# A change to a kernel

A Trainium2 kernel in raw Bass. Each change is traced through the code before it is run; then its result is given, and at the end why.

## The inputs

From the reference program:

~~~python
kernel_name = 'mk_seq_postln_d2_jaxref_r4_2edb25'
~~~

The reference program's inputs, by name, type and shape:

~~~text
L0_attn_x: float32 [2, 2048, 256]
L0_attn_qkv_w: float32 [768, 256]
L0_attn_qkv_b: float32 [768]
L0_attn_proj_w: float32 [256, 256]
L0_attn_proj_b: float32 [256]
L0_ffn_Wq: float32 [256, 256]
L0_ffn_routers: float32 [255, 256]
L0_ffn_leaf_keys: float32 [256, 256]
L0_ffn_leaf_values: float32 [256, 256]
L0_ffn_Wout_w: float32 [256, 256]
L0_ffn_Wout_b: float32 [256]
L1_attn_w_attn: float32 [256, 768]
L1_attn_w_proj: float32 [256, 256]
L1_attn_embk: float32 [256, 16]
L1_attn_embv: float32 [256, 16]
L1_ffn_Win: float32 [256, 64]
L1_ffn_bin_: float32 [64]
L1_ffn_W1: float32 [64, 16]
L1_ffn_b1: float32 [64, 16]
L1_ffn_W2: float32 [64, 16]
L1_ffn_b2: float32 [64]
L1_ffn_Wout: float32 [64, 256]
L1_ffn_bout: float32 [256]
~~~

## The kernel

This version passes the check below. Parts that the changes do not touch are left out, as marked.

~~~python
from contextlib import ExitStack
import concourse.bass as bass
from concourse import mybir
ALU = mybir.AluOpType
ACT = mybir.ActivationFunctionType
AX_X = mybir.AxisListType.X
F32 = mybir.dt.float32
BF16 = mybir.dt.bfloat16
P = 128
B, N, C = 2, 2048, 256
H, D = 16, 16
TOKENS = B * N
TILES = TOKENS // P
BT = N // P
QUAD = 4
NQUAD = H // QUAD
PASSES = B * NQUAD
DP = 32
BLK = 512
UNITS = N // BLK
SPLIT_Q = (0, 0, 1, 1, 0, 2)
SPLIT_K = (0, 1, 0, 1, 2, 0)
SROWS = len(SPLIT_Q) * D
NODES, LEAVES, DEPTH = 255, 256, 8
FM, FI = 64, 16
EPS = 1e-5
MAXPOS = 256
class Chain:
    def __init__(self, eng, sem):
        self.eng, self.sem, self.base, self.n = eng, sem, 1, 0
        eng.sem_inc(sem, 1)
    def turn(self, it, per):
        self.base, self.n = self.start + it * per, 0
    def enter(self):
        self.start = self.base + self.n
    def leave(self, turns, per):
        assert self.n == per, (self.n, per)
        self.base, self.n = self.start + turns * per, 0
    def did(self, ins):
        ins.then_inc(self.sem, 1)
        self.n += 1
    def settle(self, passed=None):
        if passed is not None:
            wait_apart(self.eng, self.sem, self.base + self.n, passed)
        else:
            self.eng.wait_ge(self.sem, self.base + self.n)
    def step(self, ins):
        self.did(ins)
        self.settle()
def wait_apart(eng, sem, value, passed):
# ... lines 51 to 275 stand in the diff
    if g < 4:
        base, step = (HALF, 4) if high else (0, 4)
        return slice(base + g, base + HALF, step)
    base = 32 if high else HALF
    return slice(base + g - 4, base + 32, 2)
def full_attention_stage(nc, sem, pre, ident, AO, QKS, VS, finished):
    item_ready, item_taken = sem(pre + "item_ready"), sem(pre + "item_taken")
    max_ready, m_loaded, dve_chain = sem(pre + "max_ready"), sem(pre + "m_loaded"), sem(pre + "dve_chain")
    st_ready, exp_done, pv_done = sem(pre + "st_ready"), sem(pre + "exp_done"), sem(pre + "pv_done")
    o_copied, o_inverse, set_up = sem(pre + "o_copied"), sem(pre + "o_inverse"), sem(pre + "set_up")
    q_loaded = [sem(pre + f"q_loaded{i}") for i in range(4)]
    k_loaded = [sem(pre + f"k_loaded{i}") for i in range(2)]
    v_loaded = [sem(pre + f"v_loaded{i}") for i in range(2)]
    PARTS = len(SPLIT_Q)
    S_TILES, ST_BANKS, PTS = 2, 3, 4
    units = [(quad, b, I) for quad in range(NQUAD) for b in range(B) for I in range(UNITS)]
    NU, NS = len(units), len(units) * BT
    def unit_scores(u):
        return [("s", u, t, (p, ch)) for t in range(4) for p in range(2) for ch in range(N // BLK)]
    per_step = len(unit_scores(0)) // BT
# ... lines 296 to 299 left out
    for s in range(NS):
        u, j = s // BT, s % BT
# ... lines 302 to 304 left out
        if u + 1 < NU and j == BT - LEAD_STEPS + 1:
# ... lines 306 to 310 left out
    with ExitStack() as c:
        sb = lambda name, shape, dt=F32: c.enter_context(nc.sbuf_tensor(pre + name, shape, dt))
        ps = lambda name, shape: c.enter_context(nc.psum_tensor(pre + name, shape, F32))
        KS = [sb(f"KS{i}", [P, QUAD, N], BF16) for i in range(2)]
        QS = [sb(f"QS{i}", [P, QUAD, BLK], BF16) for i in range(4)]
        V = [sb(f"V{i}", [P, BT, QUAD * DP]) for i in range(2)]
        PT = [sb(f"PT{i}", [P, QUAD, BLK]) for i in range(PTS)]
        OT = [sb(f"OT{i}", [P, BLK]) for i in range(2)]
        MX = [sb(f"MX{i}", [P, 16, 4]) for i in range(2)]
        NEG, NHI, NLO = sb("NEG", [P, 16]), sb("NHI", [P, 16], BF16), sb("NLO", [P, 16], BF16)
        MR, MT, REC = sb("MR", [P, 16]), sb("MT", [16, 2, P], BF16), sb("REC", [P, 4, QUAD])
        pS = [ps(f"pS{i}", [P, 2, 512]) for i in range(S_TILES)]
        pST = [ps(f"pST{i}", [P, 512]) for i in range(ST_BANKS)]
        pO = ps("pO", [P, 512])
        block = c.enter_context(nc.Block())
        @block.sync
        def _(sp):
            def load_queries(u):
                quad, b, I = units[u]
                if u >= 4:
                    sp.wait_ge(st_ready, QUAD * BT * (u - 3))
                for high in range(2):
                    for g in range(PARTS):
                        feats = slice((quad * QUAD + 2 * high) * D, (quad * QUAD + 2 * high + 2) * D)
                        part = QKS[b, 0, SPLIT_Q[g], feats, I * BLK:(I + 1) * BLK]
                        sp.dma_start(QS[u % 4][stack_slice(g, high), 2 * high:2 * high + 2, :],
                                     part.rearrange("(h d) t -> d h t", d=D)).then_inc(q_loaded[u % 4], 16)
            def load_keys(pair):
                quad, b = pair // B, pair % B
                if pair >= 2:
                    sp.wait_ge(st_ready, QUAD * BT * UNITS * (pair - 1))
                for high in range(2):
                    for g in range(PARTS):
                        feats = slice((quad * QUAD + 2 * high) * D, (quad * QUAD + 2 * high + 2) * D)
                        sp.dma_start(KS[pair % 2][stack_slice(g, high), 2 * high:2 * high + 2, :],
                                     QKS[b, 1, SPLIT_K[g], feats, :].rearrange("(h d) t -> d h t", d=D)).then_inc(k_loaded[pair % 2], 16)
            def load_values(pair):
                quad, b = pair // B, pair % B
                if pair >= 2:
                    sp.wait_ge(pv_done, BT * UNITS * (pair - 1))
                sp.dma_start(V[pair % 2][:, :, :], VS[b, quad, :, :, :]).then_inc(v_loaded[pair % 2], 16)
            def store_rows(u):
                sp.wait_ge(item_taken, number[("m", u, 0, 0)] + 1)
                for high in range(2):
                    for part in range(2):
                        row = part if high else SROWS + part
                        sp.dma_start(QS[u % 4][row:row + 1, 2 * high:2 * high + 2, :], MT[8 * high:8 * high + 8, part, :]).then_inc(m_loaded, 16)
# ... lines 358 to 382 left out
        def _(pe):
            pe.wait_ge(set_up, 8)
            def do_item(item):
# ... lines 386 to 390 left out
                if kind == "s":
                    p, chunk = k
                    if t == 0 and k == (0, 0):
                        pe.wait_ge(q_loaded[u % 4], 32 * PARTS * (u // 4 + 1))
                        pe.wait_ge(k_loaded[pair % 2], 32 * PARTS * (pair // 2 + 1))
# ... lines 396 to 459 left out
        def _(dve):
            ch = Chain(dve, dve_chain)
            def do_item(item):
# ... lines 463 to 466 left out
                if kind == "s":
                    p, chunk = k
                    part = MX[u % 2][:, :, :].rearrange("p (e r t) c -> p e r t c", e=2, r=2)[:, :, p, t, chunk:chunk + 1]
# ... lines 470 to 481 left out
                else:
# ... lines 483 to 488 left out
                    dst = AO[:, tile0:tile0 + 4, quad * QUAD * D:(quad + 1) * QUAD * D].rearrange("p t (h d) -> p t h d", h=QUAD)
# ... lines 490 to 507 left out
def relative_attention_stage(nc, sem, pre, ident, AO, QKS, VS, RS, PS, src, finished):
# ... lines 509 to 511 left out
    o_copied, o_inverse, dve_chain = sem(pre + "o_copied"), sem(pre + "o_inverse"), sem(pre + "dve_chain")
# ... lines 513 to 523 left out
    NU = len(units)
# ... lines 525 to 565 left out
    with ExitStack() as c:
        sb = lambda name, shape, dt=F32: c.enter_context(nc.sbuf_tensor(pre + name, shape, dt))
        ps = lambda name, shape: c.enter_context(nc.psum_tensor(pre + name, shape, F32))
# ... lines 569 to 573 left out
        BD = [sb(f"BD{i}", [P, QUAD, BAND]) for i in range(8)]
        REL = [sb(f"REL{i}", [P, QUAD, MAXPOS]) for i in range(4)]
        OT = [sb(f"OT{i}", [P, BLK]) for i in range(2)]
        MX = [sb(f"MX{i}", [P, QUAD, 5]) for i in range(2)]
# ... lines 578 to 580 left out
        EK, EV, EKL, EVL = sb("EK", [P, 2, D]), sb("EV", [P, 2, D]), sb("EKL", [P, D]), sb("EVL", [P, D])
# ... lines 582 to 591 left out
        def _(sp):
            def load_queries(u):
# ... lines 594 to 596 left out
                for g in range(len(SPLIT_Q)):
                    part = QKS[b, 0, SPLIT_Q[g], quad * QUAD * D:(quad + 1) * QUAD * D, I * BLK:(I + 1) * BLK]
                    sp.dma_start(QS[u % 4][g * D:(g + 1) * D, :, :], part.rearrange("(h d) t -> d h t", d=D)).then_inc(q_loaded[u % 4], 16)
            def load_keys(pair):
# ... lines 601 to 603 left out
                for g in range(len(SPLIT_K)):
                    part = QKS[b, 1, SPLIT_K[g], quad * QUAD * D:(quad + 1) * QUAD * D, :]
# ... lines 606 to 663 left out
            for p in range(-2, NU):
# ... lines 665 to 672 left out
                probs, bias = -1 <= p < NU - 1, p < NU - 2
# ... lines 674 to 704 left out
        def _(pe):
# ... lines 706 to 742 left out
            def scores(s, hh):
# ... lines 744 to 749 left out
                for h in (2 * hh, 2 * hh + 1):
# ... lines 751 to 753 left out
                    for t in range(lo, f0):
                        g = 4 * u + t
                        if kind == "rel":
                            if hh == 0 and h == 0 and j == 0:
                                pe.wait_ge(p_loaded[g % 4], 16 * (g // 4 + 1))
                            part = REL[g % 4][:, h, j * P:(j + 1) * P]
                        else:
# ... lines 761 to 763 left out
                            part = BD[g % 8][:, h, c0:c0 + P]
# ... lines 765 to 879 left out
TPI = 8
# ... lines 881 to 904 left out
def project_stage(nc, sem, pre, ident, X, AO, w_dram, bias_dram, kept=None):
    xs_ready, xt_ready, xt_copied = sem(pre + "xs_ready"), sem(pre + "xt_ready"), sem(pre + "xt_copied")
# ... lines 907 to 909 left out
    loaded, stats_done, root_done, dve_chain = sem(pre + "loaded"), sem(pre + "stats_done"), sem(pre + "root_done"), sem(pre + "dve_chain")
    tile_done = sem(pre + "tile_done")
    TURNS = TILES // TPI
    if kept is not None:
        x_there = sem(pre + "x_there")
        x_back = [sem(pre + f"x_back{i}") for i in range(TURNS)]
    with ExitStack() as c:
        sb = lambda name, shape, dt=F32: c.enter_context(nc.sbuf_tensor(pre + name, shape, dt))
        ps = lambda name, shape: c.enter_context(nc.psum_tensor(pre + name, shape, F32))
        W = sb("W", [P, 2, C])
        BIAS = sb("BIAS", [P, C]) if bias_dram is not None else None
        XS = [sb(f"XS{i}", [P, C]) for i in range(2)]
        xT = [sb(f"xT{i}", [P, 2, P]) for i in range(2)]
# ... lines 923 to 927 left out
        n_loads = 1 + (BIAS is not None)
# ... lines 929 to 940 left out
        def _(pool):
            if BIAS is not None:
                pool.wait_ge(loaded, 16 * n_loads)
                with pool.Fori(0, TILES) as n:
                    xt = X[:, bass.ds(n, 1), :].rearrange("p o c -> p (o c)")
# ... lines 946 to 964 left out
        def _(pe):
# ... lines 966 to 968 left out
            with pe.Fori(0, TURNS) as it:
                def turn(m):
                    n = it * TPI + m
                    pe.wait_ge(xt_copied, n + 1)
                    pe.wait_ge(xs_ready, n + 1)
                    for k in range(2):
                        ins = nc.tensor.transpose(pX[m % 2][:, k * P:(k + 1) * P], XS[m % 2][:, k * P:(k + 1) * P], ident[:, :])
                    ins.then_inc(xt_ready, 1)
# ... lines 977 to 987 left out
        def _(dve):
# ... lines 989 to 992 left out
            PER = 2 * TPI + 1
            with dve.Fori(0, TURNS) as it:
# ... lines 995 to 998 left out
                for m in range(TPI):
# ... lines 1000 to 1003 left out
                    xt = X[:, bass.ds(n, 1), :].rearrange("p o c -> p (o c)")
# ... lines 1005 to 1014 left out
def tree_stage(nc, sem, pre, ident, X, src):
    xs_ready, xt_ready, xt_copied = sem(pre + "xs_ready"), sem(pre + "xt_ready"), sem(pre + "xt_copied")
# ... lines 1017 to 1021 left out
    loaded, stats_done, root_done, dve_chain = sem(pre + "loaded"), sem(pre + "stats_done"), sem(pre + "root_done"), sem(pre + "dve_chain")
    tile_done, weights_made, weights_copied = sem(pre + "tile_done"), sem(pre + "weights_made"), sem(pre + "weights_copied")
    TURNS = TILES // TPI
    with ExitStack() as c:
        sb = lambda name, shape, dt=F32: c.enter_context(nc.sbuf_tensor(pre + name, shape, dt))
        ps = lambda name, shape: c.enter_context(nc.psum_tensor(pre + name, shape, F32))
        WQ, RT, LT, WO = sb("WQ", [P, 2, C]), sb("RT", [P, 2, NODES]), sb("LT", [P, 2, LEAVES]), sb("WO", [P, 2, C])
        WG, WL = sb("WG", [P, 2, LEAVES]), sb("WL", [P, 2, C])
        BIAS = sb("BIAS", [P, C])
        XS = [sb(f"XS{i}", [P, C]) for i in range(2)]
        xT = [sb(f"xT{i}", [P, 2, P]) for i in range(2)]
        G = [sb(f"G{i}", [P, 4, LEAVES]) for i in range(2)]
        PL = [sb(f"PL{i}", [P, 4, LEAVES // 2]) for i in range(2)]
# ... lines 1035 to 1049 left out
        def _(pool):
            pool.wait_ge(loaded, 16 * 5)
            with pool.Fori(0, TILES) as n:
                wait_apart(pool, xs_ready, n + 1, passed)
                xt = X[:, bass.ds(n, 1), :].rearrange("p o c -> p (o c)")
# ... lines 1055 to 1092 left out
        def _(pe):
# ... lines 1094 to 1105 left out
            with pe.Fori(0, TURNS) as it:
                def turn(m):
                    n = it * TPI + m
                    pe.wait_ge(xt_copied, n + 1)
                    pe.wait_ge(xs_ready, n + 1)
                    for k in range(2):
                        ins = nc.tensor.transpose(pX[m % 2][:, k * P:(k + 1) * P], XS[m % 2][:, k * P:(k + 1) * P], ident[:, :])
                    ins.then_inc(xt_ready, 1)
# ... lines 1114 to 1147 left out
        def _(dve):
# ... lines 1149 to 1153 left out
            PER = 2 * (2 * DEPTH - 1) + 2 * TPI + 1
            with dve.Fori(0, TURNS) as it:
                ch.turn(it, PER)
                def tree(u):
# ... lines 1158 to 1160 left out
                    first = PL[0][:, :, 0:2]
# ... lines 1162 to 1164 left out
                    for lv in range(1, DEPTH):
# ... lines 1166 to 1170 left out
                        ins = nc.vector.tensor_tensor(kids[:, :, :, 0], up, kids[:, :, :, 1], ALU.subtract)
# ... lines 1172 to 1175 left out
                def add(m):
# ... lines 1177 to 1179 left out
                    xt = X[:, bass.ds(n, 1), :].rearrange("p o c -> p (o c)")
# ... lines 1181 to 1195 left out
def mlp_stage(nc, sem, pre, ident, X, src, out):
    xs_ready, bias_added, xt_ready, xt_copied = sem(pre + "xs_ready"), sem(pre + "bias_added"), sem(pre + "xt_ready"), sem(pre + "xt_copied")
    s_ready, hi_ready, rest_ready = sem(pre + "s_ready"), sem(pre + "hi_ready"), sem(pre + "rest_ready")
    mid_ready, lo_ready = sem(pre + "mid_ready"), sem(pre + "lo_ready")
# ... lines 1200 to 1203 left out
    loaded, stats_done, root_done, dve_chain = sem(pre + "loaded"), sem(pre + "stats_done"), sem(pre + "root_done"), sem(pre + "dve_chain")
    tile_done, rep_set, stored = sem(pre + "tile_done"), sem(pre + "rep_set"), sem(pre + "stored")
    GT = 4
    GROUP = GT * P
    CHUNKS = FM * FI // P
    GPT = TPI // GT
    TURNS = TILES // TPI
# ... lines 1211 to 1217 left out
    with ExitStack() as c:
        sb = lambda name, shape, dt=F32: c.enter_context(nc.sbuf_tensor(pre + name, shape, dt))
        ps = lambda name, shape: c.enter_context(nc.psum_tensor(pre + name, shape, F32))
# ... lines 1221 to 1226 left out
        XS = [sb(f"XS{i}", [P, C]) for i in range(2)]
        xT = [sb(f"xT{i}", [P, 2, GROUP]) for i in range(2)]
        REST = sb("REST", [P, GROUP])
# ... lines 1230 to 1255 left out
        def _(pool):
            pool.wait_ge(loaded, 16 * N_LOADS)
            with pool.Fori(0, TILES // 2) as it:
                for m in range(2):
                    n = it * 2 + m
                    xt = X[:, bass.ds(n, 1), :].rearrange("p o c -> p (o c)")
# ... lines 1262 to 1266 left out
        def _(pe):
# ... lines 1268 to 1281 left out
            def features(g, u):
                pe.wait_ge(xt_copied, g * 2 + 4)
                pe.wait_ge(rest_ready, g + 1)
# ... lines 1285 to 1287 left out
            def repeat(g, u, ck):
                q = g * CHUNKS + ck
                pe.wait_ge(relu_done, q + 1)
                if ck == 0:
                    pe.wait_ge(lo_ready, g * 2 + 4)
                    pe.wait_ge(mid_ready, g + 2)
                nc.tensor.matmul(pR[ck % 2][:, :], REP[:, ck * P:(ck + 1) * P], HM[u][:, :], start=True, stop=False)
                nc.tensor.matmul(pR[ck % 2][:, :], REP[0:FM, ck * P:(ck + 1) * P], LO[u][0:FM, :], start=False, stop=True).then_inc(rep_ready, 1)
            def reduce(g, ck):
# ... lines 1297 to 1301 left out
                nc.tensor.matmul(pG[rows, :], W2[:, ck, :], HID[ck][:, :], start=(ck < 4), stop=(ck >= 4),
                                 tile_position=(0, 32 * (ck % 4)), skip_group_check=True).then_inc(chunk_added, 1)
# ... lines 1304 to 1306 left out
            for it, last in turns(pe):
                for u in range(GPT):
# ... lines 1309 to 1321 left out
                    for t in range(GT):
                        n = g * GT + t
                        pe.wait_ge(y_taken, n + 1)
                        nc.tensor.matmul(pY[t % 2][:, 0:C], GS[:, t * P:(t + 1) * P], WOUT[:, :], start=True, stop=True).then_inc(y_ready, 1)
        @block.scalar
        def _(act):
            act.sem_inc(xt_copied, 2)
            act.sem_inc(relu_done, 2)
            act.sem_inc(g_copied, 1)
            act.sem_inc(mid_ready, 1)
            act.wait_ge(loaded, 16 * N_LOADS)
            nc.scalar.activation(REP[:, :], REPF[:, :], ACT.Copy).then_inc(rep_set, 1)
            def copy_xt(g, u, pair):
                act.wait_ge(xt_ready, g * GT + (pair * 2 + 2 + 2))
                if not isinstance(g, int) or g:
                    act.wait_ge(s_ready, g)
                nc.scalar.activation(xT[u][:, :, pair * 2 * P:(pair * 2 + 2) * P], pX[pair][:, :].rearrange("p (k t) -> p k t", k=2), ACT.Copy).then_inc(xt_copied, 1)
            def first_part(g, u, before):
                act.wait_ge(s_ready, g + 1)
                if before is not None:
                    act.wait_ge(rep_ready, before * CHUNKS + 1)
                nc.scalar.activation(HM[u][:, :], pS[:, :], ACT.Identity, bias=BIN[:, 0:1]).then_inc(hi_ready, 1)
            def second_part(g, u):
                act.wait_ge(rest_ready, g + 2)
                nc.scalar.activation(HM[u][FM:P, :], REST[FM:P, :], ACT.Copy).then_inc(mid_ready, 1)
# ... lines 1347 to 1350 left out
            for it, last in turns(act):
                for u in range(GPT):
                    g, more = it * GPT + u, not (last and u == GPT - 1)
                    for ck in range(CHUNKS):
# ... lines 1355 to 1357 left out
                        nc.scalar.activation(HID[ck][:, :], pR[ck % 2][:, :], ACT.Relu, bias=B1[:, ck:ck + 1], scale=W1[:, ck:ck + 1]).then_inc(relu_done, 1)
# ... lines 1359 to 1366 left out
                    nc.scalar.activation(GS[:, :], pG[:, :], ACT.Identity, bias=B2[:, 0:1]).then_inc(g_copied, 1)
            ln_roots(nc, act, X, DEV, SHIFT, stats_done, root_done, inverse_done, half_done)
        @block.vector
        def _(dve):
            dve.sem_inc(y_taken, 2)
            dve.sem_inc(rest_ready, 1)
            dve.sem_inc(lo_ready, 2)
            dve.wait_ge(loaded, 16 * N_LOADS)
            ch = Chain(dve, dve_chain)
            ch.nc = nc
            def parts(g, u):
                dve.wait_ge(hi_ready, g + 1)
                dve.wait_ge(lo_ready, g * 2 + 2)
                dve.wait_ge(mid_ready, g + 1)
                nc.vector.scalar_tensor_tensor(out=REST[:, :], in0=pS[:, :], scalar=BIN[:, 0:1], in1=HM[u][:, :],
                                               op0=ALU.add, op1=ALU.subtract).then_inc(rest_ready, 1)
                dve.wait_ge(rest_ready, g + 2)
                nc.vector.tensor_copy(MID[:, :], REST[0:FM, :]).then_inc(lo_ready, 1)
                dve.wait_ge(lo_ready, g * 2 + 3)
                nc.vector.tensor_tensor(LO[u][0:FM, :], REST[0:FM, :], MID[:, :], ALU.subtract).then_inc(lo_ready, 1)
            parts(0, 0)
            PER = 2 * TPI + 1
            for it, last in turns(dve):
                if not last:
                    ch.enter()
                ch.turn(it, PER)
                for u in range(GPT):
                    g, more = it * GPT + u, not (last and u == GPT - 1)
                    if more:
                        parts(g + 1, (u + 1) % 2)
                    if u == 0:
                        ch.settle()
                    for t in range(GT):
# ... lines 1400 to 1402 left out
                        xt = X[:, bass.ds(n, 1), :].rearrange("p o c -> p (o c)")
                        nc.vector.tensor_tensor(xt, pY[t % 2][:, 0:C], xt, ALU.add).then_inc(y_taken, 1)
                        wait_apart(dve, y_taken, n + 3, passed)
                        ln_statistics(ch, X, BN, MV, n, u * GT + t, passed)
                ch.settle()
                ch.did(nc.vector.tensor_copy(STAT[:, bass.ds(it * TPI, TPI), :], MV[:, :, :]))
            ch.settle()
            nc.vector.tensor_scalar(DEV[:, :], STAT[:, :, 1], EPS, None, ALU.add).then_inc(stats_done, 1)
            ln_apply(nc, dve, ch, X, STAT, DEV, SHIFT, root_done, inverse_done, tile_done)
def build(nc, a, out):
    with ExitStack() as ctx:
        semaphores = {}
        cleared = []
        def sem(name):
            if name not in semaphores:
                semaphores[name] = cleared.pop() if cleared else ctx.enter_context(nc.semaphore(name))
            return semaphores[name]
        sb = lambda name, shape, dt=F32: ctx.enter_context(nc.sbuf_tensor(name, shape, dt))
        dram = lambda name, shape, dt=F32: nc.dram_tensor(name, shape, dt, kind="Internal").ap()
        ident = sb("ident", [P, P])
        AO = sb("AO", [P, TILES, C])
        QKS0 = dram("QKS0", (B, 2, 3, C, N), BF16)
        VS0 = dram("VS0", (B, NQUAD, P, BT, QUAD * DP))
        QKS1 = dram("QKS1", (B, 2, 3, C, N), BF16)
        VS1 = dram("VS1", (B, NQUAD, P, BT, QUAD * DP))
# ... lines 1428 to 1434 stand in the diff
            cleared += finished
            project_stage(nc, sem, "c_", ident, X, AO, a["L0_proj_wT"], a["L0_attn_proj_b"])
            tree_stage(nc, sem, "d_", ident, X, dict(wq=a["L0_ffn_Wq"], routersT=a["L0_routersT"], leavesT=a["L0_leavesT"],
                                                     woutT=a["L0_woutT"], bias=a["L0_ffn_Wout_b"]))
            qkv_stage(nc, sem, "e_", False, ident, X, dict(w=a["L1_attn_w_attn"], ek=a["L1_attn_embk"], ev=a["L1_attn_embv"]), QKS1, VS1, XK)
        finished = [semaphores[name] for name in semaphores if name[:2] in ("b_", "c_", "d_")]
        relative_attention_stage(nc, sem, "f_", ident, AO, QKS1, VS1,
                                 dram("RS", (RS_SLOTS, P, QUAD, RPITCH)), dram("PS", (PS_SLOTS, P, QUAD, BAND)),
                                 dict(ek=a["L1_attn_embk"], ev=a["L1_attn_embv"], ek_rev=a["L1_ek_rev"], ev_rev=a["L1_ev_rev"]), finished)
        cleared += finished
        with nc.sbuf_tensor("Y", [P, TILES, C], F32) as Y:
            project_stage(nc, sem, "g_", ident, Y, AO, a["L1_attn_w_proj"], None, XK)
            mlp_stage(nc, sem, "h_", ident, Y, dict(win2=a["L1_win_twice"], bin2=a["L1_bin_twice"], b2=a["L1_b2_rows"], w1=a["L1_w1_rows"],
                                                    b1=a["L1_b1_rows"], w2=a["L1_w2_columns"], wout=a["L1_wout_rows"], bout=a["L1_ffn_bout"],
                                                    rep=a["repeat16"]), out)
def host_arrays(inputs):
    import numpy as np
    out = {k: np.ascontiguousarray(v) for k, v in inputs.items()}
    out["L0_qkv_wT"] = np.ascontiguousarray(out.pop("L0_attn_qkv_w").T)
    for new, old in (("L0_proj_wT", "L0_attn_proj_w"), ("L0_routersT", "L0_ffn_routers"), ("L0_leavesT", "L0_ffn_leaf_values"), ("L0_woutT", "L0_ffn_Wout_w")):
        out[new] = np.ascontiguousarray(out.pop(old).T)
    for new, old in (("L1_ek_rev", "L1_attn_embk"), ("L1_ev_rev", "L1_attn_embv")):
        out[new] = np.ascontiguousarray(out[old][::-1])
    m, j = np.arange(64), np.arange(16)
    row = 32 * (m // 8 % 4) + 8 * (m // 32) + m % 8
    win, b_in = out.pop("L1_ffn_Win"), out.pop("L1_ffn_bin_")
    out["L1_win_twice"] = np.concatenate([win, win], 1)
    out["L1_bin_twice"] = np.concatenate([b_in, b_in])[:, None].copy()
    out["L1_w1_rows"] = np.ascontiguousarray(out.pop("L1_ffn_W1").reshape(8, 128).T)
    out["L1_b1_rows"] = np.ascontiguousarray(out.pop("L1_ffn_b1").reshape(8, 128).T)
    w2 = np.zeros((128, 8, 32), np.float32)
    w2[(m % 8)[:, None] * 16 + j, (m // 8)[:, None], (row % 32)[:, None]] = out.pop("L1_ffn_W2")
    b2, wout = np.zeros((128, 1), np.float32), np.zeros((128, 256), np.float32)
    b2[row, 0] = out.pop("L1_ffn_b2")
    wout[row] = out.pop("L1_ffn_Wout")
# ... lines 1470 to 1478 stand in the diff
def kernel(**inputs):
    import numpy as np
    import concourse.bacc as bacc
    from concourse import mybir
    from concourse.bass_utils import run_bass_kernel_spmd
    arrays = host_arrays({name: np.asarray(value) for name, value in inputs.items()})
    nc = bacc.Bacc("TRN2", target_bir_lowering=False, num_devices=1)
    args = {name: nc.dram_tensor(name, value.shape, mybir.dt.from_np(value.dtype), kind="ExternalInput").ap()
            for name, value in arrays.items()}
    out = nc.dram_tensor("out", (2, 2048, 256), mybir.dt.float32, kind="ExternalOutput").ap()
    build(nc, args, out)
    result = run_bass_kernel_spmd(nc, [arrays], core_ids=[0])
    return result.results[0]["out"]
~~~

## The check

Each version is built for the chip and then run in the instruction-level simulator with its race detector on. The run must end, and the outputs must be finite and agree with the reference within bounds. A version can fail by a data race, a semaphore race, a deadlock, NaN or inf, wrong values, a read of memory that it has not written, or a refusal by the build. The simulator fills memory that was never written with NaN and refuses most reads of bytes that still belong to an earlier tile. The race detector takes semaphore waits and drains, with what follows from them, as order. Queue order serves between TensorE's matmuls and transposes, except in the row-tile case below; on another engine it does not order a compute instruction's write after an earlier compute instruction's read, whatever the distance. It also counts as data races, when nothing orders them, two engines on one PSUM bank and 32-partition quadrant, reads included; two matmuls from different row tiles of one tiling mode into one bank and quadrant; and two Pool instructions in which different Q7 cores both read or both write the same 16 partitions, the cores being counted from each operand's start partition. A wait on an engine's compute instruction covers its earlier compute instructions. Most reads of SBUF or PSUM bytes last written under another tensor's name are refused, padding included.

## Change 1, to the kernel above

~~~diff
--- before.py
+++ after.py
@@ -51,225 +51,213 @@
     eng.wait_ge(sem, value)
     eng.sem_inc(passed, 1)
 def qkv_stage(nc, sem, pre, rope, ident, X, src, QKS, VS, kept=None):
-    xs_ready, xt_ready, xt_copied = sem(pre + "xs_ready"), sem(pre + "xt_ready"), sem(pre + "xt_copied")
-    qkv_ready, qk_taken, v_taken = sem(pre + "qkv_ready"), sem(pre + "qk_taken"), sem(pre + "v_taken")
-    turned, rot_ready, hi_ready = sem(pre + "turned"), sem(pre + "rot_ready"), sem(pre + "hi_ready")
-    rest_ready, mid_ready, lo_ready = sem(pre + "rest_ready"), sem(pre + "mid_ready"), sem(pre + "lo_ready")
-    products, dve_chain, loaded = sem(pre + "products"), sem(pre + "dve_chain"), sem(pre + "loaded")
+    xt_ready, xt_copied, qkv_ready = sem(pre + "xt_ready"), sem(pre + "xt_copied"), sem(pre + "qkv_ready")
+    qk_taken, v_taken, rot_ready = sem(pre + "qk_taken"), sem(pre + "v_taken"), sem(pre + "rot_ready")
+    turned, hi_ready, hi_off = sem(pre + "turned"), sem(pre + "hi_ready"), sem(pre + "hi_off")
+    mid_ready, lo_ready, products = sem(pre + "mid_ready"), sem(pre + "lo_ready"), sem(pre + "products")
+    minus_made, vst_set = sem(pre + "minus_made"), sem(pre + "vst_set")
+    ident_loaded, w_loaded, tables_loaded = sem(pre + "ident_loaded"), sem(pre + "w_loaded"), sem(pre + "tables_loaded")
     v_stored = [sem(pre + f"v_stored{i}") for i in range(2)]
     qk_stored = [sem(pre + f"qk_stored{i}") for i in range(2)]
-    n_loads = 5 if rope else 3
+    X_CUTS = (0, 2, 8, 16, 24, 32)
+    if rope:
+        x_loaded = [sem(pre + f"x_loaded{i}") for i in range(len(X_CUTS) - 1)]
     if kept is not None:
         x_kept = sem(pre + "x_kept")
-    TPI = 8
-    TURNS = TILES // TPI
-    if rope:
-        x_there = sem(pre + "x_there")
-        x_loaded = [sem(pre + f"x_loaded{i}") for i in range(TURNS)]
+    N_TABLES = 3 if rope else 2
+    T = TILES
     with ExitStack() as c:
         sb = lambda name, shape, dt=F32: c.enter_context(nc.sbuf_tensor(pre + name, shape, dt))
         ps = lambda name, shape: c.enter_context(nc.psum_tensor(pre + name, shape, F32))
         W = sb("W", [P, 2, 3 * C])
-        XS = [sb(f"XS{i}", [P, C]) for i in range(2)]
         xT = [sb(f"xT{i}", [P, 2, P]) for i in range(2)]
         QKR = [sb(f"QKR{i}", [P, 2 * C]) for i in range(2)]
-        VST = [sb(f"VST{i}", [P, H, DP]) for i in range(2)]
-        REST = [sb(f"REST{i}", [P, 4, P]) for i in range(2)]
+        VST = [sb(f"VST{i}", [P, NQUAD, 2, QUAD * DP]) for i in range(2)]
         PARTS = [sb(f"PARTS{i}", [P, 3, 4, 4 * P], BF16) for i in range(2)]
+        MINUS = sb("MINUS", [P, P], BF16)
+        v_rows = lambda n: VST[n // 2 % 2][:, :, n % 2, :].rearrange("p q (h e) -> p q h e", h=QUAD)
         if rope:
             BIAS = sb("BIAS", [P, 3 * C])
-            CS, SN = sb("CS", [P, TILES, D]), sb("SN", [P, TILES, D])
-            QKB = sb("QKB", [P, 2 * C])
-            T1, T2 = sb("T1", [P, C]), sb("T2", [P, C])
-            T3 = [sb(f"T3{i}", [P, C]) for i in range(2)]
-            T4 = [sb(f"T4{i}", [P, C]) for i in range(2)]
-            pairs = lambda t: t[:, :].rearrange("p (a h j e) -> p a h j e", a=2, h=H, e=2)
-            flat = lambda t: t[:, :].rearrange("p (a h j) -> p a h j", a=2, h=H)
-            table = lambda t, n: t[:, bass.ds(n, 1), :].rearrange("p o (a j) -> p (o a) j", a=2) \
-                .unsqueeze(2).broadcast_to([P, 2, H, D // 2])
+            TAB = [sb(f"TAB{i}", [P, TILES, 2 * D]) for i in range(2)]
+            QKB = [sb(f"QKB{i}", [P, 2 * C]) for i in range(2)]
+            T12, T34 = sb("T12", [P, 2 * C]), sb("T34", [P, 2 * C])
+            halves = lambda t: t[:, :].rearrange("p (a h f) -> p a h f", a=2, h=H)
+            pairs = lambda t: t[:, :].rearrange("p (g e) -> p g e", e=2)
+            table = lambda i, n: TAB[i][:, n, :].rearrange("p (a f) -> p a f", a=2).unsqueeze(2).broadcast_to([P, 2, H, D])
         else:
             EK, EV = sb("EK", [P, D]), sb("EV", [P, D])
-            heads = lambda t: t[:, :].unsqueeze(1).broadcast_to([P, H, D])
-        pXT = [ps(f"pXT{i}", [P, 512]) for i in range(2)]
+        pXT = ps("pXT", [P, 512])
         pQK = [ps(f"pQK{i}", [P, 512]) for i in range(2)]
         pV = [ps(f"pV{i}", [P, 512]) for i in range(2)]
-        pT = [ps(f"pT{i}", [P, 512]) for i in range(2)]
+        pT = [ps(f"pT{i}", [P, 512]) for i in range(3)]
+        part = lambda n, s: PARTS[n // 4 % 2][:, s, :, n % 4 * P:(n % 4 + 1) * P]
+        turned_of = lambda n: pT[n % 3][:, :].rearrange("p (c t) -> p c t", c=4)
         block = c.enter_context(nc.Block())
         @block.sync
         def _(sp):
-            sp.sem_inc(v_stored[0], 16)
-            sp.sem_inc(v_stored[1], 16)
-            sp.sem_inc(qk_stored[0], 64)
-            sp.sem_inc(qk_stored[1], 64)
-            sp.dma_start(W[:, :, :], src["w"].rearrange("(k p) n -> p k n", p=P)).then_inc(loaded, 16)
             if rope:
-                sp.dma_start(BIAS[:, :], src["bias"].partition_broadcast(P)).then_inc(loaded, 16)
-                sp.dma_start(CS[:, :, :], src["cos"].rearrange("(n p) e -> p n e", p=P)).then_inc(loaded, 16)
-                sp.dma_start(SN[:, :, :], src["sin"].rearrange("(n p) e -> p n e", p=P)).then_inc(loaded, 16)
-                sp.dma_start(ident[:, :], src["ident"]).then_inc(loaded, 16)
                 x_v = src["x"].rearrange("b (n p) c -> p (b n) c", p=P)
-                for g in range(TURNS):
-                    sp.dma_start(X[:, TPI * g:TPI * g + TPI, :], x_v[:, TPI * g:TPI * g + TPI, :]).then_inc(x_loaded[g], 16)
-                for g in range(TURNS):
-                    sp.wait_ge(x_loaded[g], 16)
-                    sp.sem_inc(x_there, 1)
+                load_x = lambda g: sp.dma_start(X[:, X_CUTS[g]:X_CUTS[g + 1], :], x_v[:, X_CUTS[g]:X_CUTS[g + 1], :]).then_inc(x_loaded[g], 16)
+                sp.dma_start(ident[:, :], src["ident"]).then_inc(ident_loaded, 16)
+                load_x(0)
+            sp.dma_start(W[:, :, :], src["w"].rearrange("(k p) n -> p k n", p=P)).then_inc(w_loaded, 16)
+            if rope:
+                sp.dma_start(BIAS[:, :], src["bias"].partition_broadcast(P)).then_inc(tables_loaded, 16)
+                for i in range(2):
+                    sp.dma_start(TAB[i][:, :, :], src["tables"][i]).then_inc(tables_loaded, 16)
+                for g in range(1, len(X_CUTS) - 1):
+                    load_x(g)
             else:
+                sp.dma_start(EK[:, :], src["ek"][MAXPOS - 1].partition_broadcast(P)).then_inc(tables_loaded, 16)
+                sp.dma_start(EV[:, :], src["ev"][MAXPOS - 1].partition_broadcast(P)).then_inc(tables_loaded, 16)
                 for g in range(4):
                     sp.dma_start(kept[:, 8 * g:8 * g + 8, :], X[:, 8 * g:8 * g + 8, :]).then_inc(x_kept, 16)
-                sp.dma_start(EK[:, :], src["ek"][MAXPOS - 1].partition_broadcast(P)).then_inc(loaded, 16)
-                sp.dma_start(EV[:, :], src["ev"][MAXPOS - 1].partition_broadcast(P)).then_inc(loaded, 16)
-            with sp.Fori(0, B) as b:
-                with sp.Fori(0, 2) as gg:
-                    it = b * 2 + gg
-                    for u in range(2):
-                        for m in range(4 * u, 4 * u + 4):
-                            sp.wait_ge(v_taken, it * TPI + (m + 1 + 2))
-                            sp.dma_start(VS[bass.ds(b, 1), :, :, bass.ds(gg * TPI + m, 1), :].rearrange("o q p j e -> p (o q) (j e)"),
-                                         VST[m % 2][:, :, :].rearrange("p (q h) e -> p q (h e)", q=NQUAD)
-                                         ).then_inc(v_stored[m % 2], 16)
-                        sp.wait_ge(lo_ready, it * TPI + (4 * u + 4))
-                        for ch in range(4):
-                            dst = QKS[bass.ds(b, 1), ch // 2, :, (ch % 2) * P:(ch % 2 + 1) * P, bass.ds(gg * 1024 + u * 512, 512)]
-                            sp.dma_start(dst.rearrange("o s f t -> f (o s) t"), PARTS[u][:, :, ch, :]).then_inc(qk_stored[u], 16)
+            for n in range(T + 4):
+                if n < T and n % 2:
+                    b, j = n // BT, n % BT - 1
+                    sp.wait_ge(v_taken, n + 1)
+                    sp.dma_start(VS[b, :, :, j:j + 2, :].rearrange("q p j e -> p q j e"), VST[n // 2 % 2][:, :, :, :]).then_inc(v_stored[n // 2 % 2], 16)
+                m = n - 4
+                if m >= 0 and m % 4 == 3:
+                    b, t0, u = m // BT, (m % BT - 3) * P, m // 4 % 2
+                    sp.wait_ge(lo_ready, m + 1)
+                    for ch in range(4):
+                        dst = QKS[b, ch // 2, :, (ch % 2) * P:(ch % 2 + 1) * P, t0:t0 + 4 * P]
+                        sp.dma_start(dst.rearrange("s f t -> f s t"), PARTS[u][:, :, ch, :]).then_inc(qk_stored[u], 16)
             for i in range(2):
-                sp.wait_ge(v_stored[i], 16 * (1 + TILES // 2))
-                sp.wait_ge(qk_stored[i], 64 * (1 + TURNS))
+                sp.wait_ge(v_stored[i], 16 * (T // 4))
+                sp.wait_ge(qk_stored[i], 64 * (T // 8))
             if kept is not None:
                 sp.wait_ge(x_kept, 64)
         @block.gpsimd
         def _(pool):
-            pool.sem_inc(xt_ready, 2)
-            pool.wait_ge(loaded, 16 * n_loads)
-            with pool.Fori(0, TURNS) as it:
-                if rope:
-                    pool.wait_ge(x_there, it + 1)
-                def stage_x(m):
-                    n = it * TPI + m
-                    pool.wait_ge(xt_ready, n + 1)
-                    nc.gpsimd.tensor_copy(XS[m % 2][:, :], X[:, bass.ds(n, 1), :].rearrange("p o c -> p (o c)")).then_inc(xs_ready, 1)
-                stage_x(0)
-                for m in range(TPI):
-                    n = it * TPI + m
-                    if m + 1 < TPI:
-                        stage_x(m + 1)
-                    if rope:
-                        pool.wait_ge(qk_taken, n + 3)
-                        pool.wait_ge(rot_ready, n + 1)
-                        nc.gpsimd.tensor_tensor(flat(T3[m % 2]), pairs(QKB)[:, :, :, :, 0], table(SN, n), ALU.mult).then_inc(products, 1)
-                        nc.gpsimd.tensor_tensor(flat(T4[m % 2]), pairs(QKB)[:, :, :, :, 1], table(CS, n), ALU.mult).then_inc(products, 1)
+            for i in range(2):
+                nc.gpsimd.memset(VST[i][:, :, :, :], 0.0).then_inc(vst_set, 1)
         @block.tensor
         def _(pe):
-            pe.sem_inc(qkv_ready, 2)
-            pe.sem_inc(turned, 2)
-            pe.wait_ge(loaded, 16 * n_loads)
-            with pe.Fori(0, TURNS) as it:
-                def xt(m):
-                    n = it * TPI + m
-                    pe.wait_ge(xt_copied, n + 1)
-                    pe.wait_ge(xs_ready, n + 1)
-                    for k in range(2):
-                        ins = nc.tensor.transpose(pXT[m % 2][:, k * P:(k + 1) * P], XS[m % 2][:, k * P:(k + 1) * P], ident[:, :])
-                    ins.then_inc(xt_ready, 1)
-                def tr(m):
-                    n = it * TPI + m
-                    pe.wait_ge(rest_ready, n + 1)
-                    pe.wait_ge(rot_ready, n + 3)
-                    for ch in range(4):
-                        ins = nc.tensor.transpose(pT[m % 2][:, ch * P:(ch + 1) * P], QKR[m % 2][:, ch * P:(ch + 1) * P], ident[:, :])
-                    ins.then_inc(turned, 1)
-                xt(0)
-                for m in range(TPI):
-                    n = it * TPI + m
-                    pe.wait_ge(xt_copied, n + 3)
-                    pe.wait_ge(qk_taken if rope else rot_ready, n + 1)
-                    pe.wait_ge(v_taken, n + 1)
-                    for k in range(2):
-                        nc.tensor.matmul(pQK[m % 2][:, :], xT[m % 2][:, k, :], W[:, k, 0:512], start=(k == 0), stop=(k == 1))
-                    for k in range(2):
-                        ins = nc.tensor.matmul(pV[m % 2][:, 0:C], xT[m % 2][:, k, :], W[:, k, 512:768], start=(k == 0), stop=(k == 1))
-                    ins.then_inc(qkv_ready, 1)
-                    if m + 1 < TPI:
-                        xt(m + 1)
-                    if m:
-                        tr(m - 1)
-                tr(TPI - 1)
+            def xt(n):
+                if n == 0:
+                    if rope:
+                        pe.wait_ge(ident_loaded, 16)
+                else:
+                    pe.wait_ge(xt_copied, n)
+                if rope and n in X_CUTS:
+                    pe.wait_ge(x_loaded[X_CUTS.index(n)], 16)
+                for k in range(2):
+                    ins = nc.tensor.transpose(pXT[:, k * P:(k + 1) * P], X[:, n, k * P:(k + 1) * P], ident[:, :])
+                ins.then_inc(xt_ready, 1)
+            def qkv(n):
+                if n == 0:
+                    pe.wait_ge(w_loaded, 16)
+                pe.wait_ge(xt_copied, n + 1)
+                if n >= 2:
+                    if rope:
+                        pe.wait_ge(qk_taken, n - 1)
+                    else:
+                        pe.wait_ge(rot_ready, 2 * (n - 1))
+                    pe.wait_ge(v_taken, n - 1)
+                for k in range(2):
+                    nc.tensor.matmul(pQK[n % 2][:, :], xT[n % 2][:, k, :], W[:, k, 0:512], start=(k == 0), stop=(k == 1))
+                for k in range(2):
+                    ins = nc.tensor.matmul(pV[n % 2][:, 0:C], xT[n % 2][:, k, :], W[:, k, 512:768], start=(k == 0), stop=(k == 1))
+                ins.then_inc(qkv_ready, 1)
+            def turn(n):
+                pe.wait_ge(rot_ready, 2 * (n + 1))
+                if n >= 3:
+                    pe.wait_ge(lo_ready, n - 2)
+                for ch in range(4):
+                    ins = nc.tensor.transpose(pT[n % 3][:, ch * P:(ch + 1) * P], QKR[n % 2][:, ch * P:(ch + 1) * P], ident[:, :])
+                ins.then_inc(turned, 1)
+            def take_hi_off(n):
+                if n == 0:
+                    pe.wait_ge(minus_made, 1)
+                pe.wait_ge(hi_ready, n + 1)
+                nc.tensor.matmul(turned_of(n), MINUS[:, :], part(n, 0), start=False, stop=True, skip_group_check=True).then_inc(hi_off, 1)
+            xt(0)
+            for n in range(T + 2):
+                if n + 1 < T:
+                    xt(n + 1)
+                if n < T:
+                    qkv(n)
+                if 1 <= n <= T:
+                    turn(n - 1)
+                if n >= 2:
+                    take_hi_off(n - 2)
         @block.scalar
         def _(act):
-            act.sem_inc(xt_copied, 2)
-            with act.Fori(0, TURNS) as it:
-                def copy_xt(m):
-                    n = it * TPI + m
-                    act.wait_ge(xt_ready, n + 3)
-                    act.wait_ge(qkv_ready, n + 1)
-                    nc.scalar.activation(xT[m % 2][:, :, :], pXT[m % 2][:, 0:C].rearrange("p (k t) -> p k t", k=2), ACT.Copy).then_inc(xt_copied, 1)
-                def parts(m):
-                    n, u, k = it * TPI + m, m // 4, m % 4
-                    act.wait_ge(turned, n + 3)
-                    act.wait_ge(qk_stored[u], it * 64 + 64)
-                    nc.scalar.activation(PARTS[u][:, 0, :, k * P:(k + 1) * P], pT[m % 2][:, :].rearrange("p (c t) -> p c t", c=4), ACT.Copy).then_inc(hi_ready, 1)
-                    act.wait_ge(rest_ready, n + 3)
-                    nc.scalar.activation(PARTS[u][:, 1, :, k * P:(k + 1) * P], REST[m % 2][:, :, :], ACT.Copy).then_inc(mid_ready, 1)
-                copy_xt(0)
-                for m in range(TPI):
-                    if m + 1 < TPI:
-                        copy_xt(m + 1)
-                    if m:
-                        parts(m - 1)
-                parts(TPI - 1)
+            def copy_xt(n):
+                act.wait_ge(xt_ready, n + 1)
+                if n >= 2:
+                    act.wait_ge(qkv_ready, n - 1)
+                nc.scalar.activation(xT[n % 2][:, :, :], pXT[:, 0:C].rearrange("p (k t) -> p k t", k=2), ACT.Copy).then_inc(xt_copied, 1)
+            def copy_q(n):
+                act.wait_ge(qkv_ready, n + 1)
+                if n >= 2:
+                    act.wait_ge(turned, n - 1)
+                nc.scalar.activation(QKR[n % 2][:, 0:C], pQK[n % 2][:, 0:C], ACT.Copy).then_inc(rot_ready, 1)
+            def first_part(n):
+                act.wait_ge(turned, n + 1)
+                if n % 4 == 0 and n >= 8:
+                    act.wait_ge(qk_stored[n // 4 % 2], 64 * (n // 8))
+                nc.scalar.activation(part(n, 0), turned_of(n), ACT.Copy).then_inc(hi_ready, 1)
+            def second_part(n):
+                act.wait_ge(hi_off, n + 1)
+                nc.scalar.activation(part(n, 1), turned_of(n), ACT.Copy).then_inc(mid_ready, 1)
+            if rope:
+                act.wait_ge(ident_loaded, 16)
+            nc.scalar.activation(MINUS[:, :], ident[:, :], ACT.Copy, scale=-1.0).then_inc(minus_made, 1)
+            copy_xt(0)
+            for n in range(T + 3):
+                if n + 1 < T:
+                    copy_xt(n + 1)
+                if not rope and 1 <= n <= T:
+                    copy_q(n - 1)
+                if 2 <= n < T + 2:
+                    first_part(n - 2)
+                if n >= 3:
+                    second_part(n - 3)
         @block.vector
         def _(dve):
-            dve.sem_inc(qk_taken, 2)
-            dve.sem_inc(v_taken, 2)
-            dve.sem_inc(rest_ready, 2)
-            dve.sem_inc(rot_ready, 2)
-            ch = Chain(dve, dve_chain)
+            dve.wait_ge(vst_set, 2)
             for i in range(2):
-                ch.did(nc.vector.memset(VST[i][:, :, :], 0.0))
-            ch.settle()
-            for i in range(2):
-                ch.did(nc.vector.memset(VST[i][:, :, D:D + 1], 1.0))
-            dve.wait_ge(loaded, 16 * n_loads)
-            ch.enter()
-            PER = 3 * TPI if rope else TPI
-            with dve.Fori(0, TURNS) as it:
-                ch.turn(it, PER)
-                def rest(m):
-                    n, u, k = it * TPI + m, m // 4, m % 4
-                    part = lambda s: PARTS[u][:, s, :, k * P:(k + 1) * P]
-                    dve.wait_ge(hi_ready, n + 1)
-                    nc.vector.tensor_tensor(REST[m % 2][:, :, :], pT[m % 2][:, :].rearrange("p (c t) -> p c t", c=4), part(0), ALU.subtract).then_inc(rest_ready, 1)
-                    dve.wait_ge(mid_ready, n + 1)
-                    dve.wait_ge(rest_ready, n + 3)
-                    nc.vector.tensor_tensor(part(2), REST[m % 2][:, :, :], part(1), ALU.subtract).then_inc(lo_ready, 1)
-                for m in range(TPI):
-                    n = it * TPI + m
-                    dve.wait_ge(qkv_ready, n + 3)
-                    dve.wait_ge(turned, n + 1)
-                    dve.wait_ge(v_stored[m % 2], (it * TPI + m - m % 2) * 8 + 16)
-                    vst = VST[m % 2][:, :, 0:D]
-                    pv = pV[m % 2][:, 0:C].rearrange("p (h d) -> p h d", h=H)
-                    ch.settle()
-                    if rope:
-                        nc.vector.tensor_tensor(QKB[:, :], pQK[m % 2][:, :], BIAS[:, 0:512], ALU.add).then_inc(qk_taken, 1)
-                        nc.vector.tensor_tensor(vst, pv, BIAS[:, 512:768].rearrange("p (h d) -> p h d", h=H), ALU.add).then_inc(v_taken, 1)
-                        dve.wait_ge(qk_taken, n + 3)
-                        e, o = pairs(QKB)[:, :, :, :, 0], pairs(QKB)[:, :, :, :, 1]
-                        ch.did(nc.vector.tensor_tensor(flat(T1), e, table(CS, n), ALU.mult))
-                        ch.step(nc.vector.tensor_tensor(flat(T2), o, table(SN, n), ALU.mult))
-                        ch.did(nc.vector.tensor_tensor(pairs(QKR[m % 2])[:, :, :, :, 0], flat(T1), flat(T2), ALU.subtract))
-                        dve.wait_ge(products, it * (2 * TPI) + 2 * (m + 1))
-                        ch.settle()
-                        nc.vector.tensor_tensor(pairs(QKR[m % 2])[:, :, :, :, 1], flat(T3[m % 2]), flat(T4[m % 2]), ALU.add).then_inc(rot_ready, 1)
-                    else:
-                        ch.did(nc.vector.tensor_copy(QKR[m % 2][:, 0:C], pQK[m % 2][:, 0:C]))
-                        nc.vector.tensor_tensor(vst, pv, heads(EV), ALU.add).then_inc(v_taken, 1)
-                        ch.settle()
-                        nc.vector.scalar_tensor_tensor(out=QKR[m % 2][:, C:2 * C].rearrange("p (h d) -> p h d", h=H), in0=pQK[m % 2][:, C:2 * C].rearrange("p (h d) -> p h d", h=H),
-                                                       scalar=float(D) ** -0.5, in1=heads(EK), op0=ALU.mult, op1=ALU.add).then_inc(rot_ready, 1)
-                    if m:
-                        rest(m - 1)
-                rest(TPI - 1)
-            ch.leave(TURNS, PER)
+                nc.vector.memset(VST[i][:, :, :, :].rearrange("p q j (h e) -> p (q j h) e", h=QUAD)[:, :, D:D + 1], 1.0).then_inc(vst_set, 1)
+            dve.wait_ge(tables_loaded, 16 * N_TABLES)
+            dve.wait_ge(vst_set, 4)
+            def rotate(n):
+                dve.wait_ge(qkv_ready, n + 1)
+                if n >= 4 and n % 2 == 0:
+                    dve.wait_ge(v_stored[n // 2 % 2], 16 * (n // 4))
+                pv = pV[n % 2][:, 0:C].rearrange("p (q h d) -> p q h d", q=NQUAD, h=QUAD)
+                vst = v_rows(n)[:, :, :, 0:D]
+                if rope:
+                    nc.vector.tensor_tensor(QKB[n % 2][:, :], pQK[n % 2][:, :], BIAS[:, 0:512], ALU.add).then_inc(qk_taken, 1)
+                    nc.vector.tensor_tensor(vst, pv, BIAS[:, 512:768].rearrange("p (q h d) -> p q h d", q=NQUAD, h=QUAD), ALU.add).then_inc(v_taken, 1)
+                    dve.wait_ge(qk_taken, n + 1)
+                    if n:
+                        dve.wait_ge(rot_ready, 2 * n)
+                    nc.vector.tensor_tensor(halves(T12), halves(QKB[n % 2]), table(0, n), ALU.mult).then_inc(products, 1)
+                    nc.vector.tensor_tensor(halves(T34), halves(QKB[n % 2]), table(1, n), ALU.mult).then_inc(products, 1)
+                    if n >= 2:
+                        dve.wait_ge(turned, n - 1)
+                    dve.wait_ge(products, 2 * n + 1)
+                    nc.vector.tensor_tensor(pairs(QKR[n % 2])[:, :, 0], pairs(T12)[:, :, 0], pairs(T12)[:, :, 1], ALU.subtract).then_inc(rot_ready, 1)
+                    dve.wait_ge(products, 2 * n + 2)
+                    nc.vector.tensor_tensor(pairs(QKR[n % 2])[:, :, 1], pairs(T34)[:, :, 0], pairs(T34)[:, :, 1], ALU.add).then_inc(rot_ready, 1)
+                else:
+                    if n >= 2:
+                        dve.wait_ge(turned, n - 1)
+                    heads = lambda t: t[:, :].unsqueeze(1).broadcast_to([P, H, D])
+                    nc.vector.scalar_tensor_tensor(out=QKR[n % 2][:, C:2 * C].rearrange("p (h d) -> p h d", h=H), in0=pQK[n % 2][:, C:2 * C].rearrange("p (h d) -> p h d", h=H),
+                                                   scalar=float(D) ** -0.5, in1=heads(EK), op0=ALU.mult, op1=ALU.add).then_inc(rot_ready, 1)
+                    nc.vector.tensor_tensor(vst, pv, EV[:, :].unsqueeze(1).unsqueeze(1).broadcast_to([P, NQUAD, QUAD, D]), ALU.add).then_inc(v_taken, 1)
+            def third_part(n):
+                dve.wait_ge(mid_ready, n + 1)
+                nc.vector.tensor_tensor(part(n, 2), turned_of(n), part(n, 1), ALU.subtract).then_inc(lo_ready, 1)
+            for n in range(T + 3):
+                if n < T:
+                    rotate(n)
+                if n >= 3:
+                    third_part(n - 3)
 HALF = 64
 LEAD_STEPS = 5
 def stack_slice(g, high):
@@ -1428,7 +1416,7 @@
         XK = dram("XK", (P, TILES, C))
         with nc.sbuf_tensor("X", [P, TILES, C], F32) as X:
             qkv_stage(nc, sem, "a_", True, ident, X,
-                      dict(w=a["L0_qkv_wT"], bias=a["L0_attn_qkv_b"], cos=a["rope_cos"], sin=a["rope_sin"],
+                      dict(w=a["L0_qkv_wT"], bias=a["L0_attn_qkv_b"], tables=(a["rope_even"], a["rope_odd"]),
                            ident=a["identity"], x=a["L0_attn_x"]), QKS0, VS0)
             finished = [semaphores[name] for name in semaphores if name.startswith("a_")]
             full_attention_stage(nc, sem, "b_", ident, AO, QKS0, VS0, finished)
@@ -1470,9 +1458,11 @@
     out["L1_w2_columns"], out["L1_b2_rows"], out["L1_wout_rows"] = w2, b2, wout
     inv = np.float32(1.0) / np.float32(10000.0) ** (np.arange(0, 16, 2, dtype=np.float32) / np.float32(16))
     ang = np.arange(2048, dtype=np.float32)[:, None] * inv[None, :]
-    for name, f in (("rope_cos", np.cos), ("rope_sin", np.sin)):
-        t = f(ang).astype(np.float32)
-        out[name] = np.ascontiguousarray(np.tile(np.concatenate([t * np.float32(0.25), t], 1), (2, 1)))
+    c, s = (np.tile(g(ang).astype(np.float32), (2, 1)) for g in (np.cos, np.sin))
+    for name, first, second in (("rope_even", c, s), ("rope_odd", s, c)):
+        t = np.stack([first, second], 2).reshape(4096, 16)
+        t = np.concatenate([t * np.float32(0.25), t], 1)
+        out[name] = np.ascontiguousarray(t.reshape(32, 128, 32).transpose(1, 0, 2))
     out["repeat16"] = np.tile(np.repeat(np.eye(64, dtype=np.float32), 16, 1), (2, 1))
     out["identity"] = np.eye(128, dtype=np.float32)
     return out
~~~

### Trace

1. The diff, in order.
 - Semaphores: `xs_ready`, `rest_ready`, `dve_chain`, `loaded` and `x_there` go. `hi_off`, `minus_made`, `vst_set`, `ident_loaded`, `w_loaded` and `tables_loaded` come in, with five `x_loaded`.
 - Buffers: `XS`, `REST`, `CS`, `SN`, `T1`..`T4` go. `MINUS`, `TAB`, `T12`, `T34` and a second `QKB` come in. `VST` holds two tiles a slot. PSUM: one `pXT`, two `pQK`, two `pV`, three `pT`.
 - sync: unrolled, no preset credits; V is stored by tile pairs, QK by four tiles.
 - gpsimd: only two memsets of `VST`.
 - tensor: transposes straight from `X`; new `take_hi_off` matmul with `start=False`.
 - scalar: `MINUS`; in the non-rope case `copy_q`, which increments `rot_ready`.
 - vector: `rotate`, `third_part`; rotation through two tables.
 - build and host: `tables=(rope_even, rope_odd)`.

2. PSUM and space. 1 + 2 + 2 + 3 = 8 banks, each [P, 512] fp32 = 2 KiB: exactly full. In SBUF, `TAB` is 2 × 4 KiB, `T12` and `T34` 2 KiB each, `VST` 2 × 4 KiB, and `XS`, `REST` and six temporaries are gone. Growth is small.

3. Rope tables. Host index 2j carries (c, s) in `rope_even` and (s, c) in `rope_odd`; the first 16 are scaled by 0.25 for q. `T12` pairs give e·c and o·s, subtracted; `T34` pairs give e·s and o·c, added. Shape 128 × 32 × 32 matches `TAB`. `T12` reuse: `dve.wait_ge(rot_ready, 2 * n)` waits for the previous tile's two readers. `products` 2n+1 and 2n+2 come from one engine in order. Correct.

4. VST. Pool memsets give `vst_set` 2; VectorE waits 2, writes the ones and waits 4. Store of pair 0 waits `v_taken` 2. Slot 0 is reused at n=4 after `v_stored[0]` 16; the next DMA on that semaphore goes out only after `v_taken` 6, so the counts cannot mix. At n=28 the wait is 16·7 for slot 0, whose stores so far are pairs 0, 2, ..., 12, seven of them. Final 16·8 holds.

5. pXT and xT. `xt(1)` waits `xt_copied` 1, so the single bank is free. `copy_xt(2)` waits `qkv_ready` 1, freeing `xT[0]`. X cuts 0, 2, 8, 16, 24 are each waited for at their first tile. Closed by those lines.

6. pT and PARTS. `turn(3)` waits `lo_ready` 1, after `third_part(0)` has read bank 0. `first_part(8)` waits `qk_stored[0]` 64, the four stores of tiles 0 to 3. `hi_off` orders the matmul before `second_part`, `mid_ready` orders that before `third_part`; one PSUM input each. Bank accesses on one tile are serial: turned, hi_ready, hi_off, mid_ready, lo_ready.

7. Written bits. `take_hi_off` adds with `start=False` onto four transposes in one bank. The Trainium skill's PSUM page says that a `first_mm` write clears bits across the whole 2 KiB bank on its quadrants. If each `nc.tensor.transpose` carries that flag, after the one on columns 384:512 the bits of columns 0:384 are clear, and the matmul would put -hi there instead of x - hi. The second part would be -hi and the sum of parts near 0. The flag that the transpose call sets is not printed, so this remains a serious but unproved suspicion of wrong values.

8. `rot_ready`, rope. Both increments of a tile are VectorE's, in order; `turn(n)` waits 2(n+1). Unambiguous.

9. `rot_ready`, non-rope (stage e_). One increment comes from ScalarE, `nc.scalar.activation(QKR[n % 2][:, 0:C], ...).then_inc(rot_ready, 1)`, and one from VectorE, the `scalar_tensor_tensor` on `QKR[n % 2][:, C:2 * C]`. `turn(n)` still has `pe.wait_ge(rot_ready, 2 * (n + 1))`. Can the value 2(n+1) come from one engine running a tile ahead?

10. VectorE ahead, n=0. TensorE runs iteration 0: `xt(1)`, `qkv(0)`. Iteration 1: `xt(2)`, `qkv(1)`, then `turn(0)`, waiting for 2. `qkv(1)` needs only `xt_copied` 2, since n >= 2 is false. ScalarE order: `copy_xt(0)`, `copy_xt(1)`, then in its iteration 1 `copy_xt(2)` and `copy_q(0)`. VectorE: `rotate(0)` waits `qkv_ready` 1 and gives `rot_ready` 1; `rotate(1)` waits `qkv_ready` 2, has no `turned` wait as n < 2, and gives `rot_ready` 2. No `third_part` stands between. Nothing makes `rotate(1)` wait for `copy_q(0)`. So the wait for 2 can be met by VectorE's tiles 0 and 1, with `QKR[0][:, 0:C]` not yet written.

11. Middle trip, n=10. `qkv(11)` waits `rot_ready` 20, `v_taken` 10, `xt_copied` 12. `copy_xt(11)` precedes `copy_q(10)` on ScalarE, so it does not close this. `rotate(11)` waits `qkv_ready` 12 and `turned` 10, both satisfiable before `copy_q(10)`; `third_part(7)` needs only `second_part(7)`, in ScalarE's iteration 10. VectorE then contributes 12 and ScalarE 10, total 22, which is what `turn(10)` waits for. Its other wait, `lo_ready` 8, says nothing about `copy_q(10)`. The same ambiguity recurs each trip.

12. ScalarE ahead. `copy_q(n+1)` follows `copy_xt(n+3)`, which needs `xt(n+3)`, issued after `turn(n)`; that direction closes in the middle. At n=29 no `copy_xt(32)` exists, so `copy_q(30)` may supply count 60. The bytes are still safe: `lo_ready` 27 means `third_part(26)`, after `rotate(29)` on VectorE. The wait's meaning is not.

13. Remaining removals. The Pool product path went with its waits. `kept` stores only read `X`, and TensorE only reads it too. At `MINUS`, rope waits `ident_loaded`; in e_ `ident` is long loaded. No cycle: `turn`, `first_part`, `take_hi_off`, `second_part` and `third_part` are issued one iteration after another.

14. Weighing. The ambiguity on `rot_ready` in e_ is structural: two unordered engines increment one semaphore and its intermediate values are waited on. The detector should report it as a wait that different increments can meet, before any comparison of outputs; the underlying hazard is the unordered write of `QKR[:, 0:C]` against the transpose. Wrong values by the written bits come second, as they depend on an unseen flag and show only in the final comparison. The forecast is a semaphore race on `rot_ready`.

Verdict before the run: it fails with a semaphore race (chance of passing: 5 in 100).

### Result

The version failed with a data race.

~~~text
PsumBankConflict: PSUM bank conflict (core 0): Activation READ(e_pQK0) and the earlier DVE READ(e_pQK0) both use PSUM bank 1, partitions 0-31, and nothing orders them: the earlier instruction is DVE instruction #1875 and engine Activation is only synchronized with DVE instructions through #1872.
Prior Instruction I-22149 : DVE TensorScalarPtr wait:S[e_qkv_ready]>=1 out=[dt.float32@e_QKR0_set+256:[[512, 128], [1, 256]]] in=[dt.float32@e_pQK0_set+256:[[512, 128], [1, 256]], 0.25, dt.float32@e_EK_set:[[16, 128], [0, 16], [1, 16]]] op0=AluOpType.mult reverse0=False op1=AluOpType.add reverse1=False apply_transpose=False is_tensor_scalar_addr=False is_scalar_tensor_tensor=True is_tensor_tensor_scan=False negate_second_output=False  update:S[e_rot_ready]++1
Current Instruction I-21827 : ACT Activation wait:S[e_qkv_ready]>=1 out=[dt.float32@e_QKR0_set:[[512, 128], [1, 256]]] in=[dt.float32@e_pQK0_set:[[512, 128], [1, 256]], 0, 1, 0] func=ActivationFunctionType.Copy  update:S[e_rot_ready]++1
~~~

## Trying a fix

The message names two reads of bank `e_pQK0`: VectorE's `scalar_tensor_tensor` of tile 0, its instruction #1875, on columns 256:512, and ScalarE's `copy_q(0)` on columns 0:256. Both wait only for `qkv_ready` 1; ScalarE is synchronised with VectorE only through #1872. Different columns do not help, since two engines may not read one bank and quadrant unordered. The change set this off by moving the copy from VectorE to `copy_q`. Steps 9 to 11 found the same missing order, but only as a miscount of `rot_ready`. With the copy left on ScalarE, the repair here orders each tile's two reads and fixes whose increments make 2(n+1). Strict alternation does both: `copy_q(n)` waits for 2n, VectorE's tile n for 2n+1. A separate copy semaphore would also need a second wait in `turn` and `qkv`.

~~~diff
--- before.py
+++ after.py
@@ -195,4 +195,6 @@
                 if n >= 2:
                     act.wait_ge(turned, n - 1)
+                if n:
+                    act.wait_ge(rot_ready, 2 * n)
                 nc.scalar.activation(QKR[n % 2][:, 0:C], pQK[n % 2][:, 0:C], ACT.Copy).then_inc(rot_ready, 1)
             def first_part(n):
@@ -248,4 +250,5 @@
                         dve.wait_ge(turned, n - 1)
                     heads = lambda t: t[:, :].unsqueeze(1).broadcast_to([P, H, D])
+                    dve.wait_ge(rot_ready, 2 * n + 1)
                     nc.vector.scalar_tensor_tensor(out=QKR[n % 2][:, C:2 * C].rearrange("p (h d) -> p h d", h=H), in0=pQK[n % 2][:, C:2 * C].rearrange("p (h d) -> p h d", h=H),
                                                    scalar=float(D) ** -0.5, in1=heads(EK), op0=ALU.mult, op1=ALU.add).then_inc(rot_ready, 1)
~~~

Every increment of `rot_ready` in `e_` now follows all earlier ones, so 2(n+1) means both halves of tile n, and the two bank reads are ordered. `copy_q(n)` needs VectorE's tile n-1, whose preceding `third_part(n-5)` needs only earlier ScalarE work; no cycle appears. The open risk is step 7: if the transposes clear the bank's written bits, `take_hi_off` overwrites three quarters of it and the values come out wrong. Chance of passing: 62 in 100.

The patched version gave wrong values.

~~~text
output 0 (2, 2048, 256): relative error 1.324e+00 (under 2e-2 is asked for); farthest at (0, 807, 197): 3.821347236633301 for -2.575946569442749
~~~

### A second try, on top of the first

The first fault is gone: the run reached the comparison, and a second fault that it hid now shows, the one suspected in step 7. The message gives only a relative error of 1.324 and names no line, so the cause is inferred from the code. `turn` writes four column blocks of `pT[n % 3]` by separate transposes. If each carries the first-write flag, each clears the written bits of the whole bank, as the Trainium skill's PSUM page states, and after the fourth only columns 384:512 have them set. `take_hi_off`, with `start=False`, then overwrites 0:384 with -hi, and hi plus the later parts sums to about 0. Only the first block may clear. The call as printed offers no flag, so a matmul against `ident` with `start=(ch == 0)` supplies it.

~~~diff
--- before.py
+++ after.py
@@ -167,5 +167,6 @@
                     pe.wait_ge(lo_ready, n - 2)
                 for ch in range(4):
-                    ins = nc.tensor.transpose(pT[n % 3][:, ch * P:(ch + 1) * P], QKR[n % 2][:, ch * P:(ch + 1) * P], ident[:, :])
+                    ins = nc.tensor.matmul(pT[n % 3][:, ch * P:(ch + 1) * P], QKR[n % 2][:, ch * P:(ch + 1) * P], ident[:, :],
+                                           start=(ch == 0), stop=(ch == 3), skip_group_check=True)
                 ins.then_inc(turned, 1)
             def take_hi_off(n):
~~~

A matmul computes `lhsT.T @ rhs`, so `QKR` as stationary against `ident` gives the same transposed block. The first clears the bank's bits; the other three find theirs clear, overwrite and set them. All 512 columns then have set bits, and `take_hi_off` adds -hi to x. Waits and banks are unchanged, and both stages are mended by one line. The risks are a different cause for the wrong values, or a bank clear narrower than assumed. Chance of passing: 83 in 100.

The patched version passed the check.

The runs (not on a chip) bear out the bank conflict: the first try ended its message. They bear out the written bits less closely. The last try changed only the `turn` call, but it replaced the transpose by a plain matmul as well as setting the flag. The flag that `nc.tensor.transpose` sets is not printed, so that the transposes cleared the bits stays inferred. The first try's two waits were not tested apart. They cure the conflict and the miscount, and `copy_q` stays on ScalarE; given up are, among others, the overlap of a tile's two `pQK` reads and that of `copy_q(n)` with VectorE's read of tile n-1, which lies in the other bank. "A separate copy semaphore would also need a second wait" is false: with VectorE waiting on it, `rot_ready` would cover both halves.

## Why change 1 failed

For the bank conflict the deciding rule is on the Trainium skill's PSUM page: two engines may not access one bank and quadrant together, read against read included. Before the change VectorE read both halves of `pQK`, so one engine did all the reading.

For the wrong values, a `first_mm` write clears the bits of the whole bank on its quadrants, and a later write without it adds only where the bit is set. Before the change VectorE took the first part off `pT` with `ALU.subtract`, and nothing accumulated onto the transposes.

A chip would be harmed wherever the reads overlap: the page measured ScalarE-read with VectorE-read raising `PSUM_COLLISION` (status 1004), with colliding reads mostly returning wrong data. This kernel on a chip: not run.

The trace in hindsight. No step paired the readers of `pQK`. Step 6 checked bank serialisation for `pT`, and step 9 quoted the two instructions by their `QKR` outputs, leaving out that both take `pQK[n % 2]` as input.

Steps 9 to 11 recount correctly, save that at tile 31 no later tile can supply the count, so the ambiguity does not recur there. That ambiguity on `rot_ready` is real, but step 14 forecast its semaphore race as the failure, and that was false: the bank conflict already exists at tile 0, before `turn(0)` matters. No run showed the semaphore race; the patched version lacks it, since the two engines now alternate. Step 13's "one iteration after another" is also inexact: `first_part(n)` and `take_hi_off(n)` both stand in iteration n+2 of their engines, and `second_part(n)` and `third_part(n)` both in n+3. That there is no cycle holds.

Step 7's written-bits suspicion fits the runs. With the conflict gone the values were wrong, and changing only that call, instruction and flag together, made the check pass. Ranking it behind the race was sound as to order, since the comparison comes last.

To carry over. When a change moves a PSUM access to another engine, list every access to that bank and quadrant, reads and writes, and find what orders any two on different engines, even if they touch disjoint columns. A shared producer semaphore releases both readers and orders neither. When a change adds an accumulating matmul, also ask which earlier write last cleared that bank's bits on its quadrants, and which columns have been written since.
